# A change to a kernel

A Trainium2 kernel in raw Bass. Each change is traced through the code before it is run; then its result is given, and at the end why.

## The kernel

This version passes the check below. Parts that the changes do not touch are left out, as marked.

~~~python
import numpy as np
import concourse.bass as bass
from concourse import mybir
from contextlib import ExitStack
F32 = mybir.dt.float32
I32 = mybir.dt.int32
ALU = mybir.AluOpType
ACT = mybir.ActivationFunctionType
AX = mybir.AxisListType
P = 128
EPS = 1e-5
BIG = 1.0e38
class Link:
    def __init__(self, engine, sem, start=0):
        self.engine, self.sem, self.start, self.n = engine, sem, start, 0
    def step(self, instruction):
        instruction.then_inc(self.sem, 1)
        self.n += 1
        self.engine.wait_ge(self.sem, self.start + self.n)
def gnn_program(nc, x, src, dst, ea128, ea64, W1, b1, g_mlp, be_mlp, W2, b2, g_out, be_out,
                Wproj, bproj, attn, Wout, bout, gamma, beta, out):
    N, D = x.shape
# ... lines 23 to 25 left out
    H, HD = attn.shape
    assert D == P and H * HD == P and EF * 2 == P
    J = 8
    GE = J * P
    G = -(-E // GE)
    assert G % 2 == 0
# ... lines 32 to 34 left out
    assert RP > 0
    EP = G * GE
    NOWHERE = -1000000
    WIN = 64
# ... lines 39 to 44 left out
    NB = 4
    SF = EP // P
    SLAST = E - (P - 1) * SF
    assert 0 < SLAST
    DH = D + H
    AW = max(NP + WIN, SF * H, NT * DH)
    K = 4
    B = G // K
    R = G % K
    assert B >= 3 and R > 0 and R % 2 == 0
    RING = 3
    NW = -(-NP // WIN)
    UN = max(d for d in range(1, 9) if NT % d == 0)
# ... lines 58 to 70 left out
    with ctx:
# ... lines 72 to 79 left out
        ring = sb("ring", [P, max(2 * NP, RING * K * GE)])
# ... lines 81 to 92 left out
        lgc = sb("lgc", [P, RING, K * J * H])
        exc = sb("exc", [P, RING, K * J * H])
# ... lines 95 to 97 left out
        ident = sb("ident", [P, P])
# ... lines 99 to 132 left out
        assert AW + 2 * SF + 3 <= max(2 * NP, RING * K * GE)
        dedge = ring[:, AW:AW + SF + 2].bitcast(I32)
        cap = ring[:, AW + SF + 2:AW + 2 * SF + 3]
        lgs = sb("lgs", [P, K * J, H])
        mxs = sb("mxs", [P, K * J, H])
        caps = sb("caps", [P, K * J + 1])
        capf = sb("capf", [H, 1])
        pair = sb("pair", [P, 2, H])
        rows = sb("rows", [H, 2, P])
        carry = sb("carry", [H, P + 2])
        carried = sb("carried", [P, H])
        mlast = sb("mlast", [H, 1])
        top = sb("top", [H, 1])
        fac = sb("fac", [H, 1])
        facp = sb("facp", [P, 1])
# ... lines 148 to 154 left out
        wps = [pb(f"wps{i}", [P, 512]) for i in range(2)]
# ... lines 156 to 164 left out
        def load_edges(sp, tile, t, g, s_done, s_rest, rest):
            F = t.shape[1]
            if isinstance(g, int) and g == G - 1:
# ... lines 168 to 186 left out
        def layer_norm(v, link, s_v, s_a, s_n, src3, dst3):
            with v.Fori(0, NT // UN) as b:
                for u in range(UN):
                    last = nc.vector.bn_stats(lnst[:, bass.ds(b * UN + u, 1), :].rearrange("p t s -> p (t s)"),
                                              src3[:, bass.ds(b * UN + u, 1), :].rearrange("p t d -> p (t d)"))
            link.step(v.drain())
            me, ve, mo, vo = (lnst[:, :, i] for i in (1, 2, 4, 5))
            link.step(nc.vector.tensor_tensor(dif[:, :], me, mo, ALU.subtract))
            link.step(nc.vector.tensor_tensor(dif[:, :], dif[:, :], dif[:, :], ALU.mult))
            link.step(nc.vector.tensor_tensor(var[:, :], ve, vo, ALU.add))
            link.step(nc.vector.tensor_scalar(var[:, :], var[:, :], 1.0 / D, EPS, ALU.mult, ALU.add))
            nc.vector.scalar_tensor_tensor(var[:, :], dif[:, :], 0.25, var[:, :], ALU.mult, ALU.add).then_inc(s_v, 1)
            link.step(nc.vector.tensor_tensor(nmr[:, :], me, mo, ALU.add))
            v.wait_ge(s_a, 1)
            link.step(nc.vector.reciprocal(var[:, :], var[:, :]))
            link.step(nc.vector.scalar_tensor_tensor(nmr[:, :], nmr[:, :], -0.5, var[:, :], ALU.mult, ALU.mult))
# ... lines 203 to 209 left out
        def flag_on(engine):
            return engine.value_load(flagi[0:1, 0:1], min_val=0, max_val=1)
# ... lines 212 to 224 left out
        with nc.Block() as block:
            @block.sync
            def _(sp):
# ... lines 228 to 233 left out
                for tab, arr in ((srci, src), (dsti, dst)):
                    sp.dma_start(tab[:, 0:(G - 1) * J].rearrange("p (g j) -> p g j", j=J),
                                 arr[0:(G - 1) * GE].rearrange("(g p j) -> p g j", p=P, j=J)).then_inc(s_ld, 16)
                    last = tab[:, (G - 1) * J:G * J]
                    sp.dma_start(last[0:RP, :], arr[(G - 1) * GE:(G - 1) * GE + RP * J
                                                    ].rearrange("(p j) -> p j", j=J)).then_inc(s_ld, 16)
                    if RJ:
                        sp.dma_start(last[RP:RP + 1, 0:RJ], arr[E - RJ:E].unsqueeze(0)).then_inc(s_ld, 16)
# ... lines 242 to 289 left out
            def _(v):
                link = Link(v, s_l0)
                v.wait_ge(s_io, 12)
                nc.vector.tensor_scalar(ident[:, :], rampi[:, :], 0.0, None, ALU.is_equal).then_inc(s_c0, 1)
# ... lines 294 to 297 left out
                link.step(nc.vector.memset(we2[:, :, :], 0.0))
                v.wait_ge(s_x, 16 * ROWS)
                layer_norm(v, link, s_v0, s_a0, s_nt0, xres[:, :, :], bN)
                assert link.n == LN0 + 1
                v.wait_ge(s_ld, 16 * LOADS)
                link.step(nc.vector.tensor_copy(dloc[:, :], dsti[:, :]))
                nc.vector.tensor_copy(dmiss[:, :], dsti[:, :])
                v.wait_ge(s_t0, CH + 1)
                link.step(nc.vector.tensor_tensor(
                    dloc[:, :].rearrange("p (g j) -> p g j", j=J), dloc[:, :].rearrange("p (g j) -> p g j", j=J),
                    wps[0][:, 0:G].unsqueeze(2).to_broadcast([P, G, J]), ALU.subtract))
                inside = cap[:, 0:G * J]
                link.step(nc.vector.tensor_scalar(inside, dloc[:, :], 0.0, None, ALU.is_ge))
                link.step(nc.vector.scalar_tensor_tensor(inside, dloc[:, :], float(WIN), inside, ALU.is_lt, ALU.mult))
                link.step(nc.vector.scalar_tensor_tensor(dmiss[:, :], inside, float(NOWHERE), dmiss[:, :],
                                                         ALU.mult, ALU.add))
                link.step(nc.vector.tensor_scalar(inside, dmiss[:, :], 0.0, None, ALU.is_ge))
                link.step(nc.vector.tensor_reduce(bad[:, 0:1], inside, AX.X, ALU.add))
                v.wait_ge(s_de, 16 * 5)
                link.step(nc.vector.tensor_tensor(cap[:, :], dedge[:, 1:SF + 2], dedge[:, 0:SF + 1], ALU.is_lt))
                link.step(nc.vector.memset(cap[0:1, 0:1], 0.0))
                link.step(nc.vector.tensor_reduce(bad[:, 1:2], cap[:, :], AX.X, ALU.add))
                nc.vector.tensor_tensor(bad[:, 0:1], bad[:, 0:1], bad[:, 1:2], ALU.add).then_inc(s_c0, 1)
                v.wait_ge(s_t0, CH + 3)
                nc.vector.tensor_scalar(flagi[:, :], wps[0][0:1, 511:512], 1.0, None, ALU.min)
                nc.vector.tensor_copy(pcols[:, :], wps[1][:, 0:6 * L])
# ... lines 324 to 341 left out
            def _(pe):
                pe.wait_ge(s_c0, 1)
                for c, (o, w) in enumerate(chunks):
# ... lines 345 to 347 left out
                    for t in range(w // P):
                        last = nc.tensor.transpose(nps[:, c % NB, t * P:(t + 1) * P], bN[:, o // P + t, :],
                                                   ident[:, :])
                    last.then_inc(s_t0, 1)
# ... lines 352 to 354 left out
                nc.tensor.matmul(wps[0][:, 0:G], ones[0:1, :], firsts, start=True, stop=True).then_inc(s_t0, 1)
                pe.wait_ge(s_ld, 16 * LOADS)
                nc.tensor.transpose(wps[1][:, 0:6 * L], params[:, :], ident[0:6 * L, 0:6 * L])
                nc.tensor.transpose(tps[0][:, 0:P], wp[:, 0:D], ident[:, :])
                nc.tensor.transpose(tps[0][:, P:2 * P], wp[:, D:D + 2 * EF], ident[:, :])
                nc.tensor.transpose(tps[0][:, 2 * P:3 * P], wo[:, :], ident[:, :])
                nc.tensor.transpose(tps[1][:, 0:H], selh[:, :], ident[0:H, 0:H]).then_inc(s_t0, 1)
                pe.wait_ge(s_c0, 2)
                nc.tensor.matmul(wps[0][0:1, 511:512], bad[:, 0:1], onec[:, :], start=True, stop=True).then_inc(s_t0, 1)
# ... lines 364 to 391 left out
        g_idx, g_row, g_edge, g_msg, g_relu = (sem(f"g_{x}") for x in ("idx", "row", "edge", "msg", "relu"))
# ... lines 393 to 395 left out
        LINKS = 8
        def general_window(v, q, w, s_hot_, s_win_, s_acc_, sums, credit=0):
# ... lines 398 to 401 left out
            for sums_, product, n in sums:
# ... lines 403 to 406 left out
        with nc.Block() as block:
            @block.sync
            def _(sp):
# ... lines 410 to 413 left out
                with sp.Fori(0, L) as l:
# ... lines 415 to 429 left out
                    sp.nop(nofuse=True)
                    with sp.If(flag > 0):
                        sp.wait_ge(s_acc[1], (l + 1) * PAIRS + 1)
                        sp.nop(nofuse=True)
# ... lines 434 to 438 left out
                    sp.nop(nofuse=True)
# ... lines 440 to 442 left out
            def _(p):
                flag = flag_on(p)
                with p.Fori(0, L) as l:
                    p.wait_ge(s_tab, (l + 1) * (ROWS * 16))
                    p.nop(nofuse=True)
                    with p.Fori(0, PAIRS) as k:
                        for s in range(2):
                            p.wait_ge(s_idx[s], l * PAIRS + k + 1)
                            p.nop(nofuse=True)
# ... lines 452 to 456 left out
                    with p.If(flag > 0):
                        with p.Fori(0, G) as g:
                            p.wait_ge(g_idx, l * G + g + 1)
                            p.nop(nofuse=True)
# ... lines 461 to 464 left out
                    p.nop(nofuse=True)
            @block.vector
            def _(v):
# ... lines 468 to 477 left out
                nc.vector.tensor_scalar(cap[:, :], cap[:, :], -2.0 * BIG, BIG, ALU.mult, ALU.add).then_inc(s_cap, 1)
                with v.Fori(0, L) as l:
                    link = Link(v, s_l1, l * LINKS)
                    v.wait_ge(s_bv, l * 6 + 1)
                    v.nop(nofuse=True)
# ... lines 483 to 488 left out
                    with v.Fori(0, PAIRS) as k:
                        for s in range(2):
# ... lines 491 to 510 left out
                            nc.vector.tensor_tensor(acc[:, bass.ds(first, WIN)], wps[s][:, 0:WIN],
                                                    acc[:, bass.ds(first, WIN)], ALU.add).then_inc(s_acc[s], 1)
                    v.nop(nofuse=True)
                    with v.If(flag > 0):
                        with v.Fori(0, G) as g:
# ... lines 516 to 525 left out
                            with v.Fori(0, NW) as w:
                                q = m * NW + w
                                general_window(v, q, w, g_hot, g_win, g_acc, [(acc, wps[0], P)])
                    v.nop(nofuse=True)
                    for half in range(2):
                        for c, (o, w) in enumerate(chunks):
                            if half == 0:
                                v.wait_ge(s_z1e, l * CH + c + 1)
                                last = nc.vector.bn_stats(stats[:, c, :], zbuf[:, o:o + real[c]])
                            else:
# ... lines 536 to 539 left out
                                last = nc.vector.bn_stats(stats[:, c, :], acc[:, o:o + real[c]])
                        link.step(last)
                        v.nop(nofuse=True)
                        link.step(nc.vector.bn_aggr(mv[:, :], stats[:, :, :].rearrange("p c s -> p (c s)")))
                        nc.vector.tensor_scalar(std[:, :], mv[:, 1:2], EPS, None, ALU.add).then_inc(s_bv, 1)
                        v.wait_ge(s_ba, l * 2 + half + 1)
                        link.step(nc.vector.reciprocal(std[:, :], std[:, :]))
# ... lines 547 to 549 left out
                        link.step(nc.vector.scalar_tensor_tensor(shf[:, :], mv[:, 0:1], -1.0, scl[:, :],
# ... lines 551 to 553 left out
                    assert link.n == LINKS
# ... lines 555 to 579 left out
            def _(pe):
# ... lines 581 to 584 left out
                with pe.Fori(0, L) as l:
                    for c, (o, w) in enumerate(chunks):
# ... lines 587 to 589 left out
                        for t in range(w // P):
                            last = nc.tensor.transpose(nps[:, c % NB, t * P:(t + 1) * P],
                                                       acc[:, o + t * P:o + (t + 1) * P], ident[:, :])
                        last.then_inc(s_tp, 1)
                    with pe.Fori(0, PAIRS) as k:
                        for s in range(2):
# ... lines 596 to 599 left out
                            for j in range(J):
                                last = nc.tensor.matmul(wps[s][:, 0:WIN], msg[:, s, j * D:(j + 1) * D],
                                                        hot[:, s, j, :], start=(j == 0), stop=(j == J - 1))
                            last.then_inc(s_win[s], 1)
                    for s in range(2):
                        pe.wait_ge(s_acc[s], (l + 1) * PAIRS + 1)
                    pe.nop(nofuse=True)
                    with pe.If(flag > 0):
                        with pe.Fori(0, G) as g:
                            pe.wait_ge(g_relu, l * G + g + 1)
                            pe.nop(nofuse=True)
                            with pe.Fori(0, NW) as w:
                                pe.wait_ge(g_hot, (l * G + g) * NW + w + 1)
                                for j in range(J):
                                    last = nc.tensor.matmul(wps[0][:, 0:WIN], msg[:, 0, j * D:(j + 1) * D],
                                                            hot[:, 0, j, :], start=(j == 0), stop=(j == J - 1))
                                last.then_inc(g_win, 1)
                        pe.wait_ge(g_acc, (l + 1) * (G * NW))
                        pe.nop(nofuse=True)
# ... lines 619 to 645 left out
        with nc.Block() as block:
# ... lines 647 to 656 left out
            def project2(pe, c):
# ... lines 658 to 661 left out
                for t in range(w // P):
# ... lines 663 to 666 left out
                    nc.tensor.matmul(wps[c % 2][:, t * H:(t + 1) * H], acc[:, o + t * P:o + (t + 1) * P],
                                     wna[:, :], start=True, stop=False)
                    last = nc.tensor.matmul(wps[c % 2][:, t * H:(t + 1) * H], ones[:, :], bpa[:, :],
                                            start=False, stop=True)
                last.then_inc(s_p2, 1)
            @block.tensor
            def _(pe):
                for c, (o, w) in enumerate(chunks):
# ... lines 675 to 677 left out
                    for t in range(w // P):
                        last = nc.tensor.transpose(nps[:, c % NB, t * P:(t + 1) * P],
                                                   acc[:, o + t * P:o + (t + 1) * P], ident[:, :])
                    last.then_inc(s_t2, 1)
                pe.wait_ge(s_r2, CH)
                for c, (o, w) in enumerate(chunks):
# ... lines 684 to 686 left out
                    for t in range(w // P):
                        last = nc.tensor.transpose(nps[:, c % 2, t * P:(t + 1) * P], bN[:, o // P + t, :],
                                                   ident[:, :])
                    last.then_inc(s_u2, 1)
# ... lines 691 to 694 left out
            def _(v):
                link = Link(v, s_l2)
                for c, (o, w) in enumerate(chunks):
                    v.wait_ge(s_t2, c + 1)
                    nc.vector.tensor_tensor(xres[:, o // P:(o + w) // P, :],
                                            nps[:, c % NB, 0:w].rearrange("p (t d) -> p t d", d=D),
                                            xres[:, o // P:(o + w) // P, :], ALU.add).then_inc(s_r2, 1)
                v.wait_ge(s_r2, CH)
                layer_norm(v, link, s_v2, s_a2, s_n2, xres[:, :, :], bN)
                for c, (o, w) in enumerate(chunks):
                    v.wait_ge(s_p2, c + 1)
                    t0, t1 = o // P, (o + w) // P
                    nc.vector.tensor_copy(zX[:, t0:t1, D:DH], wps[c % 2][:, 0:(t1 - t0) * H].rearrange(
                        "p (t h) -> p t h", h=H))
                    nc.vector.tensor_copy(zX[:, t0:t1, 0:D], nps[:, 2 + c % 2, 0:w].rearrange(
                        "p (t d) -> p t d", d=D)).then_inc(s_q2, 1)
            @block.sync
            def _(sp):
                sp.wait_ge(s_r2, CH)
                sp.dma_start(xres_d[:, :], xres[:, :, :].rearrange("p t d -> p (t d)")).then_inc(s_d2, 16)
                for c in range(CH):
                    sp.wait_ge(s_q2, c + 1)
                    for t, k, n, rows_ in node_rows(table2, c):
                        sp.dma_start(rows_, zX[0:n, t:t + k, :]).then_inc(s_d2, 16)
                sp.wait_ge(s_d2, 16 * (ROWS + 1))
        s_ef = [sem(f"s_ef{i}") for i in range(K)]
        s_ft = [sem(f"s_ft{i}") for i in range(2)]
        s_fs = [sem(f"s_fs{i}") for i in range(2)]
        s_pe = [sem(f"s_pe{i}") for i in range(2)]
        s_xp = [sem(f"s_xp{i}") for i in range(2)]
        s_id3 = [sem(f"s_id3{i}") for i in range(2)]
        s_g3 = [sem(f"s_g3{i}") for i in range(2)]
        s_keep = sem("s_keep")
        s_rest3 = sem("s_rest3")
        s_lgd = sem("s_lgd")
        s_lgs = sem("s_lgs")
        s_sub = sem("s_sub")
        s_exp = sem("s_exp")
        s_exd = sem("s_exd")
        s_exc = sem("s_exc")
        s_sr = sem("s_sr")
        s_sc = sem("s_sc")
        s_sl = sem("s_sl")
        s_fp = sem("s_fp")
        s_fc = sem("s_fc")
        s_f3 = sem("s_f3")
        s_h3 = [sem(f"s_h3{i}") for i in range(2)]
        s_m3 = [sem(f"s_m3{i}") for i in range(2)]
        s_w3 = [sem(f"s_w3{i}") for i in range(2)]
        s_a3 = [sem(f"s_a3{i}") for i in range(2)]
        s_z3 = sem("s_z3")
        num = zbuf
        den = xden[0:H, :]
        gx3 = gx[:, :, :].rearrange("p s (j c) -> p s j c", c=DH)
# ... lines 749 to 773 stand in the diff
                for i in range(RING):
                    iteration(k * RING + 3 + i, i)
            for b in range(3 + LOOPS * RING, B + 3):
                iteration(b, b % RING)
        with nc.Block() as block:
            @block.sync
            def _(sp):
                flag = flag_on(sp)
                def features(b, q):
                    slot = ea[:, :, :].rearrange("p s e -> p (s e)")[:, q * J * EF:(q + 1) * J * EF]
# ... lines 784 to 790 stand in the diff
                    sp.dma_start(lg_d[bass.ds(b * (K * GE), n * GE), :].rearrange("(q p j) h -> p q (j h)", p=P, j=J),
                                 lgc[:, m, 0:n * J * H].rearrange("p (q c) -> p q c", q=n)).then_inc(s_lgd, 16)
                    sp.nop(nofuse=True)
                    with sp.If(flag > 0):
                        sp.dma_start(xp_d[bass.ds(b * (K * P), n * P), :].rearrange("(q p) c -> p q c", p=P),
                                     ring_rows(m, 0, n).rearrange("p (q c) -> p q c", q=n)).then_inc(s_keep, 16)
                        sp.wait_ge(s_keep, (b + 1) * 16)
                        sp.nop(nofuse=True)
                    sp.nop(nofuse=True)
                    f = n * J
                    sp.dma_start(caps[:, 0:f], cap_d[bass.ds(b * (K * GE), n * GE)].rearrange("(p f) -> p f", f=f)
                                 ).then_inc(s_lgs, 16)
                    with nc.allow_non_contiguous_dma(reason="one word of each partition"):
                        sp.dma_start(caps[:, f:f + 1], cap_d[bass.ds(b * (K * GE) + 1, n * GE)].rearrange(
                            "(p f) -> p f", f=f)[:, f - 1:f]).then_inc(s_lgs, 16)
                    sp.dma_start(capf[:, :], cap_d[bass.ds(b * (K * GE), 1)].partition_broadcast(H)
                                 ).then_inc(s_lgs, 16)
                    sp.wait_ge(s_lgd, (b + 1) * 16)
# ... lines 809 to 823 stand in the diff
                    for i in range(RING):
# ... lines 825 to 831 stand in the diff
                with p.Fori(0, PAIRS) as k:
                    for s in range(2):
                        p.wait_ge(s_id3[s], k + 1)
                        p.nop(nofuse=True)
                        for j in range(J):
                            nc.gpsimd.indirect_dma_start(
                                gx[:, s, j * DH:(j + 1) * DH], None, table2,
                                bass.IndirectOffsetOnAxis(ap=idx[:, s, j:j + 1], axis=0)).then_inc(s_g3[s], 16)
            @block.tensor
            def _(pe):
                for s in range(2):
                    pe.sem_inc(s_pe[s], 1)
                    pe.sem_inc(s_w3[s], 1)
                def rows_step(b, m, q):
                    s, n = q % 2, count(b, q)
                    pe.wait_ge(s_ef[q], (b + 1) * 16)
                    pe.wait_ge(s_xp[s], n + 1)
                    for t in range(J // 2):
                        last = nc.tensor.transpose(
                            tps[s][:, t * P:(t + 1) * P],
                            ea[:, :, :].rearrange("p s e -> p (s e)")[:, q * J * EF + t * P:q * J * EF + (t + 1) * P],
                            ident[:, :])
                    last.then_inc(s_ft[s], 1)
                    pe.wait_ge(s_fs[s], n + 1)
                    for t in range(J // 2):
                        nc.tensor.matmul(nps[:, 2 * s + t // 2, (t % 2) * 2 * D:(t % 2 + 1) * 2 * D],
                                         eft[:, s, t * P:(t + 1) * P], we2[:, :, :].rearrange("p a d -> p (a d)"),
                                         start=True, stop=True)
                        last = nc.tensor.matmul(tps[s][:, 2 * t * H:2 * (t + 1) * H],
# ... lines 861 to 875 stand in the diff
                        nc.tensor.matmul(wps[0][:, FACP:FACP + 1], selh[:, :], fac[:, :],
                                         start=True, stop=True).then_inc(s_fp, 1)
                def sum_step(b, m, q):
                    s, n = q % 2, count(b, q)
                    pe.wait_ge(s_h3[s], n + 1)
                    pe.wait_ge(s_m3[s], n + 1)
                    pe.wait_ge(s_a3[s], n + 1)
                    for j in range(J):
                        nc.tensor.matmul(wps[s][:, 0:WIN], msg[:, s, j * D:(j + 1) * D], hot[:, s, j, :],
                                         start=(j == 0), stop=(j == J - 1))
                    for j in range(J):
                        last = nc.tensor.matmul(wps[s][0:H, DENS:DENS + WIN],
# ... lines 888 to 894 stand in the diff
                for s in range(2):
                    v.sem_inc(s_xp[s], 1)
                    v.sem_inc(s_a3[s], 1)
                for s in range(2):
                    nc.vector.tensor_copy(idx[:, s, :], srci[:, s * J:(s + 1) * J]).then_inc(s_id3[s], 1)
                nc.vector.memset(num[:, 0:NP + WIN], 0.0)
                nc.vector.memset(mlast[:, :], -BIG)
                nc.vector.memset(carry[:, :], -BIG)
                nc.vector.memset(den, 0.0).then_inc(s_z3, 1)
                v.wait_ge(s_z3, 1)
                def rows_step(b, m, q):
                    s, n = q % 2, count(b, q)
                    v.wait_ge(s_pe[s], n + 2)
                    v.wait_ge(s_g3[s], (n + 1) * (16 * J))
                    nc.vector.tensor_tensor(ring_rows(m, q).rearrange("p (j d) -> p j d", d=D),
                                            nps[:, 2 * s:2 * s + 2, :].rearrange("p b (j d) -> p (b j) d", d=D),
                                            gx3[:, s, :, 0:D], ALU.add)
                    nc.vector.tensor_tensor(
                        lgc[:, m, q * J * H:(q + 1) * J * H].rearrange("p (j h) -> p j h", h=H),
                        tps[s][:, 0:J * H].rearrange("p (j h) -> p j h", h=H),
# ... lines 915 to 927 stand in the diff
                        for h in range(H):
                            i, o = data[:, 0:f, h], mxs[:, 0:f, h]
# ... lines 930 to 966 stand in the diff
                    v.wait_ge(s_w3[s], n + 2)
                    v.wait_ge(s_a3[1 - s], n + s + 1)
                    nc.vector.tensor_tensor(num[:, bass.ds(first, WIN)], wps[s][:, 0:WIN],
                                            num[:, bass.ds(first, WIN)], ALU.add)
                    nc.vector.tensor_tensor(den[:, bass.ds(first, WIN)], wps[s][0:H, DENS:DENS + WIN],
                                            den[:, bass.ds(first, WIN)], ALU.add).then_inc(s_a3[s], 1)
# ... lines 973 to 981 stand in the diff
                        dloc[:, bass.ds((b * K + q) * J, J)].unsqueeze(2).to_broadcast([P, J, WIN]),
                        ALU.is_equal).then_inc(s_h3[s], 1)
                    v.wait_ge(s_exc, (b + 1) * 16)
                    nc.vector.tensor_tensor(
                        msg[:, s, :].rearrange("p (q d) -> p q d", d=HD),
# ... lines 987 to 1005 stand in the diff
                def rows_step(b, m, q):
                    s, n = q % 2, count(b, q)
# ... lines 1008 to 1015 stand in the diff
                        a.wait_ge(s_sub, b * 2 + 2)
                        nc.scalar.activation(mxs[:, 0:f, :], mxs[:, 0:f, :], ACT.Exp).then_inc(s_exp, 1)
# ... lines 1018 to 1024 stand in the diff
        m_step = sem("m_step")
        m_node = sem("m_node")
        m_idx = sem("m_idx")
        m_row = sem("m_row")
        m_out = sem("m_out")
        STEPS = 6
        nodemax = rec[:, :].rearrange("p (t h) -> p t h", h=H)
        with nc.Block() as block:
            @block.sync
            def _(sp):
                flag = flag_on(sp)
                with sp.If(flag > 0):
                    with sp.Fori(0, E // CB) as c:
                        sp.wait_ge(m_free, c + 1)
                        sp.dma_start(ea[:, 0, 0:CB].bitcast(I32),
                                     dst[bass.ds(c * CB, CB)].partition_broadcast(P)).then_inc(m_load, 16)
                        sp.dma_start(ea[:, 1, 0:CB * H],
                                     lg_d[bass.ds(c * CB, CB), :].rearrange("f h -> (f h)").partition_broadcast(P)
                                     ).then_inc(m_load, 16)
                    sp.wait_ge(m_free, E // CB + 1)
                    sp.dma_start(nm_d.rearrange("(t p) h -> p t h", p=P), nodemax).then_inc(m_node, 16)
                    sp.wait_ge(m_node, 16)
                    sp.nop(nofuse=True)
                    with sp.Fori(0, G) as g:
                        sp.wait_ge(m_row, (g + 1) * (16 * J))
                        sp.dma_start(by_group(mx_d, g), lg[:, :, :].rearrange("p j h -> p (j h)")
                                     ).then_inc(m_out, 16)
                    sp.wait_ge(m_out, G * 16)
                sp.nop(nofuse=True)
            @block.gpsimd
            def _(p):
                flag = flag_on(p)
                with p.If(flag > 0):
                    p.wait_ge(m_node, 16)
                    p.nop(nofuse=True)
                    with p.Fori(0, G) as g:
                        p.wait_ge(m_idx, g + 1)
                        p.nop(nofuse=True)
                        for j in range(J):
                            nc.gpsimd.indirect_dma_start(
                                lg[:, j, :], None, nm_d,
                                bass.IndirectOffsetOnAxis(ap=idg[:, j:j + 1], axis=0)).then_inc(m_row, 16)
                p.nop(nofuse=True)
            @block.vector
            def _(v):
                flag = flag_on(v)
                with v.If(flag > 0):
                    v.sem_inc(m_free, 1)
                    nc.vector.memset(rec[:, :], -BIG)
                    with v.Fori(0, E // CB) as c:
                        v.wait_ge(m_load, (c + 1) * 32)
                        nc.vector.tensor_copy(gx[:, 0, 0:CB], ea[:, 0, 0:CB].bitcast(I32)).then_inc(m_cast, 1)
                        v.wait_ge(m_cast, c + 1)
                        v.nop(nofuse=True)
                        with v.Fori(0, NT) as t:
                            n = [(c * NT + t) * STEPS]
                            def step(i):
                                i.then_inc(m_step, 1)
                                n[0] = n[0] + 1
                                v.wait_ge(m_step, n[0])
                            step(nc.vector.tensor_scalar(gx[:, 0, CB:2 * CB], gx[:, 0, 0:CB], nodeid[:, 0:1],
                                                         2.0 * BIG, ALU.is_equal, ALU.mult))
                            step(nc.vector.tensor_scalar(gx[:, 0, CB:2 * CB], gx[:, 0, CB:2 * CB], BIG, None,
                                                         ALU.subtract))
                            step(nc.vector.tensor_tensor(
# ... lines 1090 to 1092 left out
                            step(nc.vector.tensor_reduce(blockmax[:, :], gx[:, 1, 0:CB * H].rearrange(
                                "p (h f) -> p h f", h=H), AX.X, ALU.max))
                            step(nc.vector.tensor_tensor(rec[:, bass.ds(t * H, H)], rec[:, bass.ds(t * H, H)],
                                                         blockmax[:, :], ALU.max))
                            step(nc.vector.tensor_scalar(gx[:, 0, 0:CB], gx[:, 0, 0:CB], float(P), None,
# ... lines 1098 to 1104 left out
                v.nop(nofuse=True)
# ... lines 1106 to 1112 left out
        with nc.Block() as block:
            @block.sync
            def _(sp):
# ... lines 1116 to 1122 left out
                sp.nop(nofuse=True)
            @block.vector
            def _(v):
# ... lines 1126 to 1132 left out
                v.nop(nofuse=True)
            @block.scalar
            def _(a):
# ... lines 1136 to 1139 left out
                a.nop(nofuse=True)
        h_load, h_msg, h_hot, h_win, h_acc, h_zero = (
            sem(f"h_{x}") for x in ("load", "msg", "hot", "win", "acc", "zero"))
        with nc.Block() as block:
            @block.sync
            def _(sp):
# ... lines 1146 to 1152 left out
                sp.nop(nofuse=True)
            @block.vector
            def _(v):
                flag = flag_on(v)
                with v.If(flag > 0):
# ... lines 1158 to 1161 left out
                    v.nop(nofuse=True)
                    with v.Fori(0, G) as g:
# ... lines 1164 to 1171 left out
                        v.nop(nofuse=True)
                        with v.Fori(0, NW) as w:
                            general_window(v, g * NW + w, w, h_hot, h_win, h_acc,
                                           [(num, wps[0], P), (den, tps[0], H)], credit=1)
                v.nop(nofuse=True)
            @block.tensor
            def _(pe):
                flag = flag_on(pe)
                with pe.If(flag > 0):
                    with pe.Fori(0, G) as g:
                        pe.wait_ge(h_msg, (g + 1) * 2)
                        pe.nop(nofuse=True)
                        with pe.Fori(0, NW) as w:
                            pe.wait_ge(h_hot, g * NW + w + 1)
                            for j in range(J):
                                nc.tensor.matmul(wps[0][:, 0:WIN], msg[:, 0, j * D:(j + 1) * D], hot[:, 0, j, :],
                                                 start=(j == 0), stop=(j == J - 1))
                            for j in range(J):
                                last = nc.tensor.matmul(tps[0][0:H, 0:WIN], lg[:, j, :], hot[:, 0, j, :],
                                                        start=(j == 0), stop=(j == J - 1))
                            last.then_inc(h_win, 1)
                pe.nop(nofuse=True)
# ... lines 1194 to 1212 left out
        with nc.Block() as block:
            def project(pe, c):
# ... lines 1215 to 1218 left out
                for t in range(w // P):
                    nc.tensor.matmul(wps[c % 2][:, t * P:(t + 1) * P], num[:, o + t * P:o + (t + 1) * P],
                                     woT[:, :], start=True, stop=False)
                    last = nc.tensor.matmul(wps[c % 2][:, t * P:(t + 1) * P], ones[:, :], bo[:, :],
                                            start=False, stop=True)
                last.then_inc(s_p6, 1)
# ... lines 1225 to 1232 left out
            def _(pe):
                for t in range(NT):
                    last = nc.tensor.transpose(tps[0][:, t * H:(t + 1) * H], den[0:H, t * P:(t + 1) * P],
                                               ident[0:H, 0:H])
                last.then_inc(s_k6, 1)
                pe.wait_ge(s_q6, 2)
                for c, (o, w) in enumerate(chunks):
                    if c >= 2:
                        pe.wait_ge(s_i6, c - 1)
                    for t in range(w // P):
                        last = nc.tensor.transpose(nps[0:H, c % 2, t * P:(t + 1) * P],
                                                   rec[:, (o // P + t) * H:(o // P + t + 1) * H], ident[:, :])
                    last.then_inc(s_j6, 1)
# ... lines 1246 to 1259 left out
            def _(v):
                link = Link(v, s_l6)
# ... lines 1262 to 1273 left out
                layer_norm(v, link, s_y6, s_a6, s_n6, aN, bN)
# ... lines 1275 to 1285 left out
            def _(a):
                def rows6(c):
                    o, w = chunks[c]
                    a.wait_ge(s_p6, c + 1)
                    nc.scalar.activation(acc[:, o:o + w], wps[c % 2][:, 0:w], ACT.Relu).then_inc(s_h6, 1)
# ... lines 1291 to 1325 left out
~~~

## The check

Each version is built for the chip and then run in the instruction-level simulator with its race detector on. The run must end, and the outputs must be finite and agree with the reference within bounds. A version can fail by a data race, a semaphore race, a deadlock, NaN or inf, wrong values, a read of memory that it has not written, or a refusal by the build. The simulator fills memory that was never written with NaN and refuses most reads of bytes that still belong to an earlier tile.

## Change 1, to the kernel above

~~~diff
--- before.py
+++ after.py
@@ -749,25 +749,33 @@
         LINKS3 = 12
         DENS, TURN, FACP = WIN, 2 * WIN, 2 * WIN + 2 * P
         assert RING == 3
-        LOOPS = (B - 3) // RING
+        LOOPS = (B - 4) // RING
         def groups_of(b):
             return R if isinstance(b, int) and b == B else K
         def count(b, q):
             return b * (K // 2) + q // 2
         def ring_rows(m, q, n=1):
             return ring[:, (m * K + q) * GE:(m * K + q + n) * GE]
-        def by_chunks(engine, rows, turn, sums, ahead):
+        def by_chunks(engine, rows, between, sums, after, ahead):
             def iteration(b, m):
                 edge = isinstance(b, int)
                 for q in range(K):
-                    if not (edge and b > B) and q < groups_of(b):
-                        rows(b, m, q)
-                    if ahead and 1 <= q <= 2 and not (edge and (b < 1 or b > B + 1)):
-                        turn(b - 1, (m - 1) % RING, q - 1)
+                    if not ahead:
+                        if not (edge and b > B) and q < groups_of(b):
+                            rows(b, m, q)
+                    elif q + 1 < groups_of(b) and not (edge and b > B):
+                        rows(b, m, q + 1)
+                    elif q + 1 == K and not (edge and b >= B):
+                        rows(b + 1, (m + 1) % RING, 0)
+                    maxima = not (edge and (b < 1 or b > B + 1))
+                    if maxima:
+                        between(b - 1, q)
                     if not (edge and b < 2) and q < groups_of(b - 2 if edge else b):
                         sums(b - 2, (m - 2) % RING, q)
-                    if not ahead and q < 2 and not (edge and (b < 1 or b > B + 1)):
-                        turn(b - 1, (m - 1) % RING, q)
+                    if maxima:
+                        after(b - 1, q)
+            if ahead:
+                rows(0, 0, 0)
             for b in range(3):
                 iteration(b, b)
             with engine.Fori(0, LOOPS) as k:
@@ -784,7 +792,7 @@
                     if not (isinstance(b, int) and b == 0):
                         sp.wait_ge(s_ft[q % 2], count(b - 1, q) + 1)
                     load_edges(sp, slot, ea64, b * K + q, s_ef[q], s_rest3, 16)
-                def move(b, m):
+                def logits(b, m):
                     n = groups_of(b)
                     for s in range(2):
                         sp.wait_ge(s_xp[s], count(b, n) + 1)
@@ -809,15 +817,25 @@
                     sp.dma_start(lgs[:, 0:f, :].rearrange("p f h -> p (f h)"),
                                  lg_d[bass.ds(b * (K * GE), n * GE), :].rearrange("(p f) h -> p (f h)", f=f)
                                  ).then_inc(s_lgs, 16)
+                def exponentials(b, m):
+                    n = groups_of(b)
                     sp.wait_ge(s_exd, (b + 1) * 16)
                     sp.dma_start(exc[:, m, 0:n * J * H].rearrange("p (q c) -> p q c", q=n),
                                  ex_d[bass.ds(b * (K * GE), n * GE), :].rearrange("(q p j) h -> p q (j h)", p=P, j=J)
                                  ).then_inc(s_exc, 16)
                 def chunk(b, m):
-                    for q in range(groups_of(b)):
+                    edge = isinstance(b, int)
+                    for q in range(2, groups_of(b)):
                         features(b, q)
-                    if not (isinstance(b, int) and b == 0):
-                        move(b - 1, (m - 1) % RING)
+                    if not (edge and b == 0):
+                        logits(b - 1, (m - 1) % RING)
+                    if not (edge and b == B):
+                        for q in range(2):
+                            features(b + 1, q)
+                    if not (edge and b == 0):
+                        exponentials(b - 1, (m - 1) % RING)
+                features(0, 0)
+                features(0, 1)
                 for b in range(3):
                     chunk(b, b)
                 with sp.Fori(0, LOOPS) as k:
@@ -825,7 +843,8 @@
                         chunk(k * RING + 3 + i, i)
                 for b in range(3 + LOOPS * RING, B + 1):
                     chunk(b, b % RING)
-                move(B, B % RING)
+                logits(B, B % RING)
+                exponentials(B, B % RING)
                 sp.wait_ge(s_exc, (B + 1) * 16)
             @block.gpsimd
             def _(p):
@@ -861,15 +880,19 @@
                                                 eft[:, s, t * P:(t + 1) * P],
                                                 wea[:, :, :].rearrange("p a h -> p (a h)"), start=True, stop=True)
                     last.then_inc(s_pe[s], 1)
-                def turn_step(b, m, turn):
-                    pe.wait_ge(s_sr, b * 4 + 2 * turn + 1)
-                    o = TURN
-                    nc.tensor.transpose(wps[0][0:H, o:o + P], pair[:, 0, :], ident[:, :])
-                    nc.tensor.transpose(wps[0][0:H, o + P:o + 2 * P], pair[:, 1, :], ident[:, :]).then_inc(s_sc, 1)
-                    pe.wait_ge(s_sr, b * 4 + 2 * turn + 2)
-                    pe.nop(nofuse=True)
-                    c = 2 if turn == 1 else 0
-                    nc.tensor.transpose(wps[1][:, TURN:TURN + H], carry[:, c:c + P], ident[0:H, 0:H]).then_inc(s_sc, 1)
+                def after_step(b, q):
+                    if q < 2:
+                        pe.wait_ge(s_sr, b * 4 + 2 * q + 1)
+                        nc.tensor.transpose(wps[0][0:H, TURN:TURN + P], pair[:, 0, :], ident[:, :])
+                        nc.tensor.transpose(wps[0][0:H, TURN + P:TURN + 2 * P], pair[:, 1, :],
+                                            ident[:, :]).then_inc(s_sc, 1)
+                def between_step(b, q):
+                    turn = q - 1
+                    if turn in (0, 1):
+                        pe.wait_ge(s_sr, b * 4 + 2 * turn + 2)
+                        pe.nop(nofuse=True)
+                        nc.tensor.transpose(wps[turn][:, TURN:TURN + H], carry[:, 2 * turn:2 * turn + P],
+                                            ident[0:H, 0:H]).then_inc(s_sc, 1)
                     if turn == 1:
                         pe.wait_ge(s_exp, b * 2 + 1)
                         pe.nop(nofuse=True)
@@ -888,7 +911,7 @@
                                                 exc[:, m, (q * J + j) * H:(q * J + j + 1) * H], hot[:, s, j, :],
                                                 start=(j == 0), stop=(j == J - 1))
                     last.then_inc(s_w3[s], 1)
-                by_chunks(pe, rows_step, turn_step, sum_step, ahead=True)
+                by_chunks(pe, rows_step, between_step, sum_step, after_step, ahead=True)
             @block.vector
             def _(v):
                 link = [Link(v, s_sl)]
@@ -915,13 +938,8 @@
                         gx3[:, s, :, D:DH], ALU.add).then_inc(s_xp[s], 1)
                     v.wait_ge(s_xp[s], n + 2)
                     nc.vector.tensor_copy(idx[:, s, :], srci[:, bass.ds((b * K + q + 2) * J, J)]).then_inc(s_id3[s], 1)
-                def turn_step(b, m, turn):
+                def turn(b, back):
                     f = groups_of(b) * J
-                    back = turn == 1
-                    if not back:
-                        link[0] = Link(v, s_sl, b * LINKS3)
-                        v.wait_ge(s_lgs, (b + 1) * 64)
-                    step = link[0].step
                     cp = caps[:, 1:f + 1][:, ::-1] if back else caps[:, 0:f]
                     data = mxs if back else lgs
                     def scans(initial):
@@ -930,37 +948,58 @@
                             if back:
                                 i, o = i[:, ::-1], o[:, ::-1]
                             last = nc.vector.tensor_tensor_scan(o, cp, i, initial(h), ALU.min, ALU.max)
-                        step(last)
-                    scans(lambda h: -BIG)
+                        return last
+                    return f, cp, scans
+                def maxima_ends(b, back):
+                    f, cp, scans = turn(b, back)
+                    link[0].step(scans(lambda h: -BIG))
                     end = 0 if back else f - 1
                     nc.vector.tensor_copy(pair[:, 0, :], mxs[:, end, :])
-                    step(nc.vector.tensor_reduce(pair[:, 1, 0:1], cp, AX.X, ALU.min))
+                    link[0].step(nc.vector.tensor_reduce(pair[:, 1, 0:1], cp, AX.X, ALU.min))
                     nc.vector.tensor_copy(pair[:, 1, 1:H], pair[:, 1, 0:1].to_broadcast([P, H - 1])).then_inc(s_sr, 1)
-                    v.wait_ge(s_sc, b * 4 + 2 * turn + 1)
-                    o = TURN
+                def maxima_across(b, back):
+                    v.wait_ge(s_sc, b * 4 + 2 * back + 1)
                     if not back:
                         nc.vector.tensor_copy(carry[:, 0:1], mlast[:, :])
-                    step(nc.vector.tensor_copy(rows[:, :, :],
-                                               wps[0][0:H, o:o + 2 * P].rearrange("h (a p) -> h a p", a=2)))
+                    link[0].step(nc.vector.tensor_copy(rows[:, :, :], wps[0][0:H, TURN:TURN + 2 * P].rearrange(
+                        "h (a p) -> h a p", a=2)))
                     d0, d1, o = rows[:, 1, :], rows[:, 0, :], carry[:, 1:P + 1]
                     if back:
                         d0, d1, o = d0[:, ::-1], d1[:, ::-1], o[:, ::-1]
                     nc.vector.tensor_tensor_scan(o, d0, d1, -BIG if back else mlast[:, 0:1],
                                                  ALU.min, ALU.max).then_inc(s_sr, 1)
-                    v.wait_ge(s_sr, b * 4 + 2 * turn + 2)
+                    v.wait_ge(s_sr, b * 4 + 2 * back + 2)
                     if back:
-                        step(nc.vector.scalar_tensor_tensor(top[:, :], carry[:, 1:2], capf[:, 0:1], carry[:, 0:1],
-                                                            ALU.min, ALU.max))
+                        link[0].step(nc.vector.scalar_tensor_tensor(top[:, :], carry[:, 1:2], capf[:, 0:1],
+                                                                    carry[:, 0:1], ALU.min, ALU.max))
                         nc.vector.tensor_tensor(top[:, :], carry[:, 0:1], top[:, :], ALU.subtract).then_inc(s_sub, 1)
                     else:
-                        step(nc.vector.tensor_copy(mlast[:, :], carry[:, P:P + 1]))
-                    v.wait_ge(s_sc, b * 4 + 2 * turn + 2)
-                    step(nc.vector.tensor_copy(carried[:, :], wps[1][:, TURN:TURN + H]))
-                    scans(lambda h: carried[:, h:h + 1])
+                        link[0].step(nc.vector.tensor_copy(mlast[:, :], carry[:, P:P + 1]))
+                def maxima_within(b, back):
+                    f, cp, scans = turn(b, back)
+                    v.wait_ge(s_sc, b * 4 + 2 * back + 2)
+                    link[0].step(nc.vector.tensor_copy(carried[:, :], wps[int(back)][:, TURN:TURN + H]))
+                    link[0].step(scans(lambda h: carried[:, h:h + 1]))
                     if back:
                         nc.vector.tensor_tensor(mxs[:, 0:f, :], lgs[:, 0:f, :], mxs[:, 0:f, :],
                                                 ALU.subtract).then_inc(s_sub, 1)
-                        assert link[0].n == LINKS3, link[0].n
+                def between_step(b, q):
+                    if q in (1, 2):
+                        maxima_across(b, q == 2)
+                def after_step(b, q):
+                    if q == 0:
+                        link[0] = Link(v, s_sl, b * LINKS3)
+                        v.wait_ge(s_lgs, (b + 1) * 64)
+                        maxima_ends(b, False)
+                    if q == 1:
+                        maxima_within(b, False)
+                        maxima_ends(b, True)
+                    if q == 2:
+                        maxima_within(b, True)
+                        assert link[0].n == LINKS3
+                    if q == 3:
+                        v.wait_ge(s_fp, b + 1)
+                        nc.vector.tensor_copy(facp[:, :], wps[0][:, FACP:FACP + 1]).then_inc(s_fc, 1)
                 def add_window(b, q):
                     s, n = q % 2, count(b, q)
                     first = v.value_load(dsti[0:1, bass.ds((b * K + q) * J, 1)], min_val=0, max_val=N - 1)
@@ -973,9 +1012,6 @@
                 def sum_step(b, m, q):
                     s, n = q % 2, count(b, q)
                     start = isinstance(b, int) and b == 0
-                    if q == 2:
-                        v.wait_ge(s_fp, b + 2)
-                        nc.vector.tensor_copy(facp[:, :], wps[0][:, FACP:FACP + 1]).then_inc(s_fc, 1)
                     v.wait_ge(s_w3[s], n + 1)
                     nc.vector.tensor_tensor(
                         hot[:, s, :, :], win[:, :].unsqueeze(1).to_broadcast([P, J, WIN]),
@@ -987,19 +1023,21 @@
                         ring_rows(m, q).rearrange("p (q d) -> p q d", d=HD),
                         exc[:, m, q * J * H:(q + 1) * J * H].unsqueeze(2).to_broadcast([P, J * H, HD]),
                         ALU.mult).then_inc(s_m3[s], 1)
+                    if q in (1, 2) and not (isinstance(b, int) and b == B):
+                        v.wait_ge(s_sc, (b + 1) * 4 + 2 * q)
                     if q > 0:
                         add_window(b, q - 1)
                     elif not start:
                         add_window(b - 1, K - 1)
                         first = v.value_load(dsti[0:1, bass.ds(b * (K * J), 1)], min_val=0, max_val=N - 1)
-                        v.wait_ge(s_fc, b)
+                        v.wait_ge(s_fc, b + 1)
                         v.wait_ge(s_a3[(K - 1) % 2], count(b - 1, K - 1) + 2)
                         nc.vector.tensor_tensor(num[:, bass.ds(first, 1)], num[:, bass.ds(first, 1)],
                                                 facp[:, 0:1], ALU.mult)
                         nc.vector.tensor_tensor(den[:, bass.ds(first, 1)], den[:, bass.ds(first, 1)],
                                                 fac[:, :], ALU.mult).then_inc(s_f3, 1)
                         v.wait_ge(s_f3, b)
-                by_chunks(v, rows_step, turn_step, sum_step, ahead=False)
+                by_chunks(v, rows_step, between_step, sum_step, after_step, ahead=False)
                 add_window(B, R - 1)
             @block.scalar
             def _(a):
@@ -1008,8 +1046,8 @@
                     a.wait_ge(s_ft[s], n + 1)
                     a.wait_ge(s_pe[s], n + 1)
                     nc.scalar.copy(eft[:, s, :], tps[s][:, :]).then_inc(s_fs[s], 1)
-                def turn_step(b, m, turn):
-                    if turn == 1:
+                def between_step(b, q):
+                    if q == 2:
                         f = groups_of(b) * J
                         a.wait_ge(s_sub, b * 2 + 1)
                         nc.scalar.activation(fac[:, :], top[:, :], ACT.Exp).then_inc(s_exp, 1)
@@ -1018,7 +1056,7 @@
                         a.wait_ge(s_exp, b * 2 + 2)
                         a.dma_start(ex_d[bass.ds(b * (K * GE), f * P), :].rearrange("(p f) h -> p (f h)", f=f),
                                     mxs[:, 0:f, :].rearrange("p f h -> p (f h)")).then_inc(s_exd, 16)
-                by_chunks(a, rows_step, turn_step, lambda b, m, q: None, ahead=True)
+                by_chunks(a, rows_step, between_step, lambda b, m, q: None, lambda b, q: None, ahead=True)
         m_free = sem("m_free")
         m_load = sem("m_load")
         m_cast = sem("m_cast")
~~~

### Trace

1. The hunks in order.
 - `LOOPS` becomes `(B - 4) // RING`. `by_chunks` gains `between` and `after`; with `ahead`, rows run one group early.
 - Sync: `move` splits into `logits` and `exponentials`. `features(b+1, 0..1)` moves before `exponentials(b-1)`, touching `ea`, `s_ef`, `s_ft`, `lgs`, `caps`, `exc`.
 - PE: `turn_step` splits. Pair transposes go to `wps[0]` in `after`; carry transposes go to `wps[turn]` in `between`, where the FACP matmul also sits.
 - Vector: the turn splits into ends, across and within. The `facp` copy moves to `after` q=3, a wait on `s_sc` is added before `add_window`, and `s_fc` is awaited at b+1.
 - Scalar: its turn work now sits at `between` q=2, with rows ahead.

2. Trip bounds. The last dynamic b is at most 3+(B-4)-1 = B-2, so `rows(b + 1, ...)` and `features(b + 1, q)` reach at most B-1, a full chunk. Chunk B is always touched with an integer b, so `g == G - 1` is recognised. Would B=3 break it? Then LOOPS=-1, which is no trip count. The assert allows B=3; the value of E is not printed. For B≥4, LOOPS≥0.

3. Is each row group run once on the ahead engines? rows(0,0) comes first. Iteration 0 gives (0,1),(0,2),(0,3),(1,0); iteration 2 ends with (3,0); the loop starts with (3,1). Iteration B-1 gives (B,0) at q=3. With R even, above 0 and below 4, R=2: iteration B gives (B,1) at q=0 and nothing at q=1 or q=3. All groups are covered once and in order, so `count` stays right.

4. Rows handshake. PE rows(b,2) waits `s_xp[0]` ≥ 2b+2: one initial credit plus 2b+1 increments, the last by vector rows(b,0), which vector reaches without PE's q=1 step. PE rows(b+1,0) waits for 2b+3, met by vector rows(b,2). Vector reads `tps[s]` and `nps[2s..]` while PE writes the other s. The wait for the same s keeps one bank from serving both. The scalar copy waits `s_ft` and is answered by `s_fs`, in the same sequence as PE's.

5. Sync feed, a middle chunk b: features(b,2), features(b,3), logits(b-1), features(b+1,0), features(b+1,1), exponentials(b-1). features(b+1,1) waits `s_ft[1]` ≥ 2b+1, raised by rows(b,1) at PE iteration b, q=0, whose load was issued in chunk b-1. PE rows(b+1,0) at q=3 needs the load issued before `exponentials`, so the `s_exd` wait cannot block it. logits(b-1) needs all vector rows(b-1), whose loads (b-1,2) and (b-1,3) came at the start of chunk b-1. No cycle appears.

6. Can logits(b) overwrite `lgs`, `caps` or `capf` still in use? exponentials(b-1) precedes it on sync with `sp.wait_ge(s_exd, ...)`. That DMA follows scalar's exponential, which follows `s_sub` from vector's last read of `lgs`. The same chain guards `mxs`: vector's next scan waits `s_lgs` ≥ (b+1)*64, behind the completed `s_exd`. Four DMAs of 16 make 64. `exc` slot (b mod 3) was last read by the sums of b-3, whose windows vector awaited before chunk b's maxima.

7. `s_sc` and `s_sr` per chunk c, base 4c. Vector after0 gives sr+1, PE after0 gives sc+1; vector across gives sr+2, PE between1 gives sc+2; vector after1 gives sr+3, PE after1 gives sc+3; vector across-back gives sr+4, PE between2 gives sc+4. Each vector wait, `b * 4 + 2 * back + 1` or `+ 2`, matches. The added wait at sum(b,q) runs beside maxima of b+1: q=1 asks (b+1)*4+2, q=2 asks +4. PE raises both in `between`, before its own sum q. It needs only vector's `between`, already issued. At b==B there are no maxima and the wait is skipped.

8. Bank `wps[0]`. PE sum q=0 writes windows, then after0 writes TURN. Vector's first read is the across copy, after sc+1. PE's carry transpose waits sr+2, raised after that copy. Vector's `add_window(b, 0)` reads `wps[0]` only after sc+2, so that read is separated from the transpose. The after1 transpose waits sr+3, which vector raises after reading the window and `carried`. FACP waits `s_exp`, which needs `s_sub`, which follows the back across copy. PE sum q=2 waits `s_h3` and `s_m3`, issued by vector after that copy. The Trainium skill's PSUM page makes any two engines on one bank and quadrant a collision, so disjoint columns would not suffice; these waits supply real order.

9. Bank `wps[1]`. The back carry transpose at between2 waits sr+4. The earlier vector read was `add_window(b-1, 3)` at q=0. `add_window(b, 1)` comes after sc+4. Could PE sum q=3 hit vector's within-back read? It waits `s_h3[1]` and `s_m3[1]`, from vector instructions after `after` q=2. The skill describes VectorE's queue as strict FIFO, so the read comes first.

10. `facp`. After q=3, vector waits `s_fp` ≥ b+1, raised once per chunk including 0. PE's window writes to `wps[0]` at sum q=2 were awaited through `s_w3[0]` in `add_window(b, 2)`. PE's next write there waits for next iteration's hot and msg, behind the copy. FACP is column 64*2+256 = 384, past the pair transposes' 128..383. sum(b,0) at iteration b+2 waits `s_fc` ≥ b+1: chunks 0..b are copied, and chunk b's factor is the latest. Scalar rewrites `fac` only after vector's across-back, behind `v.wait_ge(s_f3, b)`.

11. Link count: two steps each for ends, across and within is 6 per direction, 12 in all, equal to `LINKS3`. `link[0]` is rebuilt at after q=0, before the first across at q=1.

12. `carry`: forward transposes columns 0:128, back 2:130, equal to P+2 wide. The back scan overwrites after within-forward waited sc+2. `pair` is rewritten only after across waited sc+1; the next chunk's write comes after sc+3 was awaited.

13. Cross-engine cycle at q=2: vector across-back needs PE after1; PE between2 raises sc+4, then waits for scalar's `fac`; scalar needs only rows(b,3) and `s_sub`. Scalar's second exponential needs vector after2, which needs PE sum q=1, already done. The cycle stays open. At the end, iteration B+1 takes chunk B's maxima and sums of B-1; iteration B+2 waits `s_fc` ≥ B+1, met.

14. Weighing: no fault is found. The riskiest new access is the carry transpose into `wps[0]` beside vector's window read, closed by `v.wait_ge(s_sc, (b + 1) * 4 + 2 * q)`. The residual risk is B=3 and the unprinted lines. The forecast is a pass.

Verdict before the run: it passes the check (chance of passing: 84 in 100).

### Result

The version passed the check.

## Why change 1 passed

A near version deadlocked:

~~~text
DeadlockException: Deadlock detected!
simulate(): machine quiescent with 5 timeline(s) still parked — deadlock:
  The program has branches, so an instruction said to be still to come may never run.
  Core 0: DVE is stuck at I-6392 (TensorLoad, kernel.py:1005): s_sc (Sem192) is 204 and must be >= 206. Everything found on this core that adds to it has run; PE I-4284 (Matmult, kernel.py:894) is the last in program order.
[cut]
~~~

From that version to this one:

~~~diff
--- before.py
+++ after.py
@@ -1024,5 +1024,5 @@
                         exc[:, m, q * J * H:(q + 1) * J * H].unsqueeze(2).to_broadcast([P, J * H, HD]),
                         ALU.mult).then_inc(s_m3[s], 1)
-                    if q in (1, 2):
+                    if q in (1, 2) and not (isinstance(b, int) and b == B):
                         v.wait_ge(s_sc, (b + 1) * 4 + 2 * q)
                     if q > 0:
~~~

The maxima now run between the window sums, so the carry transpose enters `wps[0]` or `wps[1]` near vector's read of the same bank. `v.wait_ge(s_sc, (b + 1) * 4 + 2 * q)` holds `add_window` until that transpose is complete. The bank rule comes from the Trainium skill's PSUM page: two engines on one bank and quadrant collide even at disjoint columns. A version without the wait was not run.

The wait has to stop where the maxima stop. They run for chunks 0 to B, and PE adds four to `s_sc` per chunk: two in `after_step`, two in `between_step`. The total is 4(B + 1). Sums of chunk b run beside maxima of b + 1, so sums of chunk B have no partner.

The near version waited there too. With q = 1 it asked for 4(B + 1) + 2. Its message gives 204 present and 206 required, hence B = 50, and says every increment found had run. That count is settled by code and message together.

The passing line adds `not (isinstance(b, int) and b == B)`. Chunk B is always unrolled with an integer b, so the guard is decided at build. For b = B - 1 the wait asks at most 4(B + 1) = 204, which PE reaches.

On a chip. No chip run of this version is shown, and a pass in the simulator leaves that open.

The trace in hindsight. Step 7 decided it: it set the added wait beside the maxima of b+1 and noted the skip at b==B, exactly what the near version lacked. Steps 8 and 9 gave the bank reason for the wait.

One wording in step 7 is false: "It needs only vector's `between`, already issued". To raise those counts PE must also pass its `rows_step` waits on `s_ef`, `s_xp` and `s_fs`, and its `after_step` waits on `s_sr`, which vector raises in `after_step`. All of these come from earlier work, so no cycle forms.

The other counts recheck: 12 links, FACP at column 384, four DMAs making 64. The open doubt of step 2 is settled: the message implies B = 50, so LOOPS is 15, the last dynamic b is 47, and the B=3 case does not arise.

To carry over. When a software pipeline gains a wait on the work of the next chunk, compare its largest value with the total increments at the last chunk, where no next chunk exists, and check that the guard excludes exactly that trip.
